# A change to a kernel

A Trainium2 kernel in raw Bass. Each change is traced through the code before it is run; then its result is given, and at the end why.

## The inputs

From the reference program:

~~~python
kernel_name = 'mk_gnn_preln_d4_gnn_r8_1a58f6'
~~~

The reference program's inputs, by name, type and shape:

~~~text
x: float32 [1250, 512]
src: int32 [40000]
dst: int32 [40000]
edge_attr_20: float32 [40000, 20]
edge_attr_4: float32 [40000, 4]
edge_type_32: int32 [40000]
edge_weight: float32 [40000]
edge_weight1: float32 [40000, 1]
L0_gnn_bases: float32 [8, 512, 512]
L0_gnn_w_comp: float32 [32, 8]
L0_gnn_h_bias: float32 [512]
L1_gnn_W1: float32 [512, 512]
L1_gnn_b1: float32 [512]
L1_gnn_W2: float32 [512, 512]
L1_gnn_b2: float32 [512]
L2_gnn_w_in2f_s: float32 [128, 32]
L2_gnn_w_in2f_v: float32 [128, 32]
L2_gnn_W1: float32 [20, 32]
L2_gnn_b1: float32 [32]
L2_gnn_W2: float32 [32, 192]
L2_gnn_b2: float32 [192]
L2_gnn_w_f2o1_s: float32 [64, 128]
L2_gnn_w_f2o1_v: float32 [64, 128]
L2_gnn_w_f2o2_s: float32 [128, 128]
L2_gnn_w_f2o2_v: float32 [128, 128]
L3_gnn_label: int32 [1]
L3_gnn_W1_l: float32 [512, 512]
L3_gnn_W1_r: float32 [512, 512]
L3_gnn_b1: float32 [512]
L3_gnn_W2_l: float32 [512, 512]
L3_gnn_W2_r: float32 [512, 512]
L3_gnn_b2: float32 [512]
~~~

## The kernel

This version passes the check below. Parts that the changes do not touch are left out, as marked.

~~~python
import concourse.bass as bass
from concourse import mybir
from contextlib import ExitStack
P = 128
NODES, FEAT, EDGES = 1250, 512, 40000
BLOCKS = -(-NODES // P)
LAST = NODES - (BLOCKS - 1) * P
HALF = BLOCKS // 2
KIN = FEAT // P
CHUNKS = 320
REAL_CHUNKS = -(-EDGES // P)
TAIL = EDGES - (REAL_CHUNKS - 1) * P
# ... lines 13 to 20 left out
QUAD = 4
# ... lines 22 to 56 left out
    def up(self):
        self.n = self.n + 1
        return 1
def graph_layers(nc, src, dst, dst_next, etype, norm, attr, x, bases, w_comp, h_bias, g_w1, g_b1, g_w2, g_b2,
# ... lines 61 to 71 left out
    with ctx:
        def sb(scope, name, shape, dt):
            return scope.enter_context(nc.sbuf_tensor(name, shape, dt))
        def sem(name):
            return ctx.enter_context(nc.semaphore(name))
        ident = sb(ctx, "ident", [P, P], f32)
        ones = sb(ctx, "ones", [P, P], f32)
        below = sb(ctx, "below", [P, P], bf16)
        ones_b = sb(ctx, "ones_b", [P, P], bf16)
# ... lines 81 to 97 left out
        deg = sb(ctx, "deg", [P, BLOCKS], f32)
        dis = sb(ctx, "dis", [P, BLOCKS], f32)
        inv = sb(ctx, "inv", [P, BLOCKS], f32)
        epsb = sb(ctx, "epsb", [P, 1], f32)
        iota_w = sb(ctx, "iota_w", [P, WIN], f32)
        sized_i = sb(ctx, "sized_i", [P, 2], i32)
        one_off = sb(ctx, "one_off", [P, 2], f32)
        turn = sb(ctx, "turn", [P, 2], f32)
        z_scope = ExitStack()
        z = sb(z_scope, "z", [P, KIN, BASES, DSTP], f32)
        zk = [z[:, k, :, :].rearrange("p b d -> p (b d)") for k in range(KIN)]
        x_in = zk[KIN - 1][:, 0:BLOCKS * FEAT].rearrange("p (n f) -> p n f", f=FEAT)
        coef_scope = ExitStack()
        coef = sb(coef_scope, "coef", [P, CHUNKS, BASES], f32)
        offs = sb(coef_scope, "offs", [P, CHUNKS], f16)
        part = ExitStack()
        gath = sb(part, "gath", [P, RING, FEAT], f32)
        idx = sb(part, "idx", [P, 2, 2 * RING], i32)
        hit = sb(part, "hit", [P, 2, QUAD, WIN], f32)
        shared = ExitStack()
        et_i = sb(shared, "et_i", [QUAD * SLICES, ETS * P], i32)
        shared.close()
        shared = ExitStack()
        et_1 = sb(shared, "et_1", [P, 2, ETS * P], bf16)
        shared.close()
        spread = sb(part, "spread", [P, 2, QUAD, BASES, WIN], f32)
        et_b = sb(part, "et_b", [QUAD * SLICES, ETS * P], bf16)
        et_sel = sb(part, "et_sel", [QUAD * SLICES, SLICES, QUAD, RELS], bf16)
        norm_f = sb(part, "norm_f", [P, CHUNKS], f32)
        wc_blk = sb(part, "wc_blk", [P, QUAD * BASES], f32)
        wc_part = sb(part, "wc_part", [P, 3, QUAD * BASES], bf16)
        rel_id = sb(part, "rel_id", [P, 1], f32)
        pid = sb(part, "pid", [P, 1], f32)
        pid_i = sb(part, "pid_i", [P, 2], i32)
        inside = sb(part, "inside", [P, 1], f32)
        near_n = sb(part, "near_n", [P, BLOCKS + 1 + HALF], f32)
        near_b = sb(part, "near_b", [1, BLOCKS + 2 + HALF], f32)
        part.close()
        tmp_a, tmp_b, tmp_i = gath[:, 7, 0:CHUNKS], gath[:, 6, 0:CHUNKS], gath[:, 5, 0:CHUNKS].bitcast(i32)
        win_f, col_id = gath[0:1, 4, 0:CHUNKS], gath[:, 3, 0:P]
        near_hot = gath[:, 0, :].bitcast(bf16)[:, 0:BLOCKS * NEAR_CHUNKS].rearrange("p (s t) -> p s t", s=BLOCKS)
        next_i, rising = gath[:, 2, 0:CHUNKS].bitcast(i32), gath[:, 1, 0:CHUNKS]
        coef_scope.close()
        part = ExitStack()
        cnt = sb(part, "cnt", [P, BLOCKS, DSTP], u16)
        xt = sb(part, "xt", [P, 2, FEAT], f32)
        hot_s = sb(part, "hot_s", [P, PAIRS, 2, P], f16)
        hot_d = sb(part, "hot_d", [P, QUAD, AWIN], f16)
        base_t = sb(part, "base_t", [P, KIN, FEAT], f32)
        att = sb(part, "att", [P, 2, QUAD, ROW], f32)
        part.close()
        z_scope.close()
        cnt_f = cnt[:, :, :].rearrange("p s d -> p (s d)").bitcast(f32)
        sort_t = base_t[:, :, :].rearrange("p k f -> p (k f)")
        zero_t = att[:, 0, :, :].rearrange("p c w -> p (c w)")
        src_neg = src_i[:, :].bitcast(f32)
        run_sum, place, blk_f, slot_f, blk_i, in_blk = (sort_t[:, CHUNKS * i:CHUNKS * (i + 1)] for i in range(6))
        blk_i, in_blk = blk_i.bitcast(i32), in_blk[:, 0:CHUNKS // 2].bitcast(bf16)
        x_low = [z[:, 2, 0:KIN, m * P:(m + 1) * P] for m in range(HALF)]
        x_add = [z[:, 1, 0:KIN, m * P:(m + 1) * P] for m in range(HALF)]
        bias0 = z[:, 2, 5, 0:FEAT]
        deg_part = [z[:, 3, 0, 0:HALF * P], z[:, 3, 1, 0:NODES - HALF * P]]
        x_high = [z[:, 0, j, 0:FEAT] for j in range(5)]
        late = ExitStack()
        shared = ExitStack()
        adj_any = sb(shared, "adj_any", [P, BLOCKS, NODES], f32)
        shared.close()
        adj = sb(late, "adj", [P, BLOCKS, NODES], f32r)
        xs = sb(late, "xs", [P, BLOCKS, FEAT], f32)
        shared = ExitStack()
        u = sb(shared, "u", [P, RING, QUAD + 1, P], f32)
        shared.close()
        hs = sb(late, "hs", [P, BLOCKS, FEAT], f32r)
        ht = sb(late, "ht", [P, KIN, NODES], f32)
        shared = ExitStack()
# ... lines 173 to 180 stand in the diff
        sw = sb(late, "sw", [P, QUAD, HID], f32)
        yr = sb(late, "yr", [P, 2, QUAD * QUAD, 4], f32)
        msg = sb(late, "msg", [P, 2, QUAD, MSG], f32)
        hot = sb(late, "hot", [P, 2, QUAD, P], f32)
        soft = sb(late, "soft", [P, 2, QUAD * P], f32)
        hid = sb(late, "hid", [P, 2, QUAD * P], f32)
        wa = sb(late, "wa", [P, KIN, FEAT], f32)
        seg_i = sb(late, "seg_i", [1, PLACES], i32)
        wb = sb(late, "wb", [P, KIN, FEAT], f32)
        b_a = sb(late, "b_a", [P, FEAT], f32)
        b_b = sb(late, "b_b", [P, FEAT], f32)
        ws_t = sb(late, "ws_t", [P, HID], f32)
        wv_t = sb(late, "wv_t", [P, HID], f32)
        at = sb(late, "at", [P, 2, QUAD, QUAD, ROW], f32)
        agg = sb(late, "agg", [P, BLOCKS * MSG], f32)
        flat = sb(late, "flat", [P, 14 * P], f32)
        low = sb(late, "low", [P, 2, FEAT], f32)
        src_of = sb(late, "src_of", [P, 2, QUAD * QUAD, 1], i32)
        at_t = sb(late, "at_t", [P, QUAD * P], f32)
        iota_h = sb(late, "iota_h", [P, P], f32)
        w1_blk = sb(late, "w1_blk", [P, P], f32)
# ... lines 202 to 208 stand in the diff
        row_neg = sb(late, "row_neg", [P, 1], f32)
        seg_k = sb(late, "seg_k", [1, BLOCKS], f32)
        late.close()
        seg_f, seg_g = (t[0:1, 0:PLACES] for t in (at_t, flat))
        os_t, ov_t, qs_t, qv_t = (flat[:, P * i:P * (i + 1)] for i in range(4))
        agg_t = flat[:, 4 * P:8 * P].rearrange("p (a j n) -> p a j n", a=2, j=2)
        ssp = flat[:, 8 * P:14 * P].rearrange("p (a j n) -> p a j n", a=2, j=3)
        sv_t = at[:, :, :, :, :].rearrange("p a s c w -> p a s (c w)")
        u_out = agg[:, BLOCKS * P:2 * BLOCKS * P].rearrange("p (n f) -> p n f", f=P)
        w1_t = [xt[:, 0, :], xt[:, 1, :], z[:, 3, 4, 0:FEAT], z[:, 3, 5, 0:FEAT]]
        ps_all = ctx.enter_context(nc.psum_tensor("ps", [P, 8, 512], f32))
        ps = [ps_all[:, i, :] for i in range(8)]
        acc = ps_all[:, 3:8, :].rearrange("p i n -> p (i n)")
        def semaphores(names):
            return [sem(n) for n in names.split()]
        ld_tab, ld_wc, ld_bias, st_h, st_zero, ld_w12, st_u, ld_mp, ld_mq, ld_x1 = semaphores(
            "ld_tab ld_wc ld_bias st_h st_zero ld_w12 st_u ld_mp ld_mq ld_x1")
        ld_x = semaphores("ld_xp0 ld_xp1 ld_xp2 ld_xp3 ld_xp4")
        ld_et, ld_norm, row_ok, sel_ok, et_ok, et_pe, wc_ok, wc_up, wc_low = semaphores(
            "ld_et ld_norm row_ok sel_ok et_ok et_pe wc_ok wc_up wc_low")
        ld_base = semaphores("ld_base0 ld_base1 ld_base2 ld_base3")
        ld_xl, ld_xz, ld_xh, st_x = semaphores("ld_xl ld_xz ld_xh st_x")
        ld_att, st_att = semaphores("ld_att0 ld_att1"), semaphores("st_att0 st_att1")
        ld_at = semaphores("ld_at0 ld_at1")
        st_o = semaphores("st_o0 st_o1")
        gathered = [sem(f"gathered{i}") for i in range(RING)]
        u_in = [sem(f"u_in{i}") for i in range(RING)]
        const, zero_ok, cnt_in, hit_ok, g_o, ga_o, z_zero, z_zero_a, et_hot, win_out, win_pe, cnt_pe, coef_pe, coef_ok, fit_ok = semaphores(
            "const zero_ok cnt_in hit_ok g_o ga_o z_zero z_zero_a et_hot win_out win_pe cnt_pe coef_pe coef_ok fit_ok")
        src_ok, hot_abs, hot_src = semaphores("src_ok hot_abs hot_src")
        ln_stat, ln_std, ln_rs, ln_h = semaphores("ln_stat ln_std ln_rs ln_h")
        idx_ok, spread_ok, z_pe, z_add = semaphores("idx_ok spread_ok z_pe z_add")
        g_idx, g_gath, g_spread, g_pe, g_add, edges_done = semaphores(
            "g_idx g_gath g_spread g_pe g_add edges_done")
        in_ok, rank_pe, rank_ok, cnt_zero = semaphores("in_ok rank_pe rank_ok cnt_zero")
        hot_ok, a_pe, a_add, ga_hot, ga_pe, ga_add, cnt_done = semaphores(
            "hot_ok a_pe a_add ga_hot ga_pe ga_add cnt_done")
        tile_pe, half_pe, o_free, o_done, att_ok = semaphores(
            "tile_pe half_pe o_free o_done att_ok")
        adj_act, adj_ok, deg_pe, deg_ok, deg_sq, dis_ok, bias_ok, low_ok = semaphores(
            "adj_act adj_ok deg_pe deg_ok deg_sq dis_ok bias_ok low_ok")
        h_row, tr_pe, ht_ok, lin_pe, hi_ok, agg_pe, pr_pe, out_ok = semaphores(
            "h_row tr_pe ht_ok lin_pe hi_ok agg_pe pr_pe out_ok")
        u_pe, u_ev, t_pe, t_act, h_pe, h_act, h_ok, w_pe, y_ok, p_ok, v_ok, m_ok, m_pe, agg_ok, pre_ok = semaphores(
            "u_pe u_ev t_pe t_act h_pe h_act h_ok w_pe y_ok p_ok v_ok m_ok m_pe agg_ok pre_ok")
        q_t, q_ev, q_o, q_act, q_ok, q_pe, q_x = semaphores("q_t q_ev q_o q_act q_ok q_pe q_x")
        dve_o, act_o = semaphores("dve_o act_o")
        at_free, near_pe, near_ev = semaphores("at_free near_pe near_ev")
        ld_w1, ld_mu, ld_w3, ld_w4, ld_w5, ld_next, split_ok = semaphores("ld_w1 ld_mu ld_w3 ld_w4 ld_w5 ld_next split_ok")
        TURN = (5, 4)
        OCT = 2 * QUAD
        OCTS = REAL_CHUNKS // OCT
        LAST_ORDER = [HALF - 1, 0, 1, 2, 3]
        RANK_QUAD, SLOT_QUAD, SLOT_STEPS = 2, 2 + 2 * BLOCKS, 13
        CLEARED = BLOCKS * DSTP // 4
        TILES = BASES * KIN
        EARLY, LOWER, UPPER = JOINS[3], JOINS[HALF], JOINS[HALF] + TILES
        BASE_CHUNK, PER_CHUNK = 4 * (SLOT_QUAD + 4) + 4, (21, 50)
        COUNT_FROM = 8
        assert JOINS[1] + TILES == EARLY and LOWER == EARLY + TILES and REAL_CHUNKS == OCTS * OCT + 1
        def tile_of(s):
            return s % TILES if s < LOWER else s - LOWER
        def users(s):
            return [n for n in range(BLOCKS) if JOINS[n] <= s < JOINS[n] + TILES]
        ORDERED = [(s, n) for s in range(UPPER - KIN) for n in users(s)]
        EARLY_N = len([s for s, n in ORDERED if s < EARLY])
        COUNTED = len(ORDERED) - EARLY_N - COUNT_FROM
        def counted(i):
            return max(0, min(REAL_CHUNKS, (i + 1 - COUNT_FROM) * REAL_CHUNKS // COUNTED))
        def due(c):
            return max(0, min(EARLY_N, (c + 1 - BASE_CHUNK) * PER_CHUNK[0] // PER_CHUNK[1]))
        def tile_end(s):
            return len([1 for t, n in ORDERED if t <= s]) - EARLY_N - 1
        LOW_OCT, LOW_STEP = counted(tile_end(LOWER + 6)) // OCT + 1, 2
# ... lines 283 to 319 left out
        def _(sp):
# ... lines 321 to 336 left out
            for i in range(FILLS):
                sp.wait_ge(rank_pe, i + 1)
                sp.dma_start(slots[i * SLOTS // FILLS:(i + 1) * SLOTS // FILLS, :].rearrange(
                                 "(p a r) c -> p a (r c)", p=P, r=ZROW // ROW),
                             zero_t.unsqueeze(1).broadcast_to([P, SLOTS * ROW // P // FILLS // ZROW, ZROW]))\
# ... lines 342 to 397 left out
        def _(act):
# ... lines 399 to 537 left out
            for n in range(BLOCKS + 2):
# ... lines 539 to 543 left out
                if n >= 2:
# ... lines 545 to 547 left out
                    nc.scalar.activation(u_out[0:r, m, :], ps[6 + m % 2][0:r, 0:P], ACT.Copy, scale=scale_b)\
                        .then_inc(u_ev, 1)
                    act.wait_ge(u_ev, m + 1)
                    act.dma_start(u_rows[m * P:m * P + r, :], u_out[0:r, m, :]).then_inc(st_u, 16)
            def radial(st, r, par, s8):
                if more(r + 1) and s8 % QUAD == 2:
# ... lines 554 to 556 left out
                    nc.scalar.activation(hot_u[:, :], at_t[:, :], ACT.Relu, bias=1.0, scale=-1.0).then_inc(near_ev, 1)
# ... lines 558 to 646 left out
        def _(pool):
# ... lines 648 to 657 left out
            nc.gpsimd.memset(ones_b[:, :], 1.0)
# ... lines 659 to 767 left out
        def _(pe):
            mm = nc.tensor.matmul
            pe.wait_ge(const, 2)
            pe.wait_ge(win_out, 1)
            mm(ps[5][:, 0:CHUNKS], ones[0:1, :], win_f, start=True, stop=True).then_inc(win_pe, 1)
            pe.wait_ge(cnt_in, 1)
            mm(ps[6][0:1, 0:1], inside[:, 0:1], ones[:, 0:1], start=True, stop=True).then_inc(cnt_pe, 1)
            def spread_types(i):
                j, half = i // 2, i % 2
                mm(ps[3 + half][:, :], et_sel[:, j, :, :].rearrange("p q r -> p (q r)"), et_b[:, half * 4 * P:(half + 1) * 4 * P],
# ... lines 778 to 783 left out
            for i in range(2 * SLICES):
                j, half = i // 2, i % 2
                if i == BLOCKS:
                    pe.wait_ge(cnt_in, 3)
                    mm(ps[6][0:1, 1:BLOCKS + 2 + HALF], ones[:, 0:1], near_n[:, :], start=True, stop=True).then_inc(cnt_pe, 1)
# ... lines 789 to 791 left out
                for g in range(half * ETS // 2, (half + 1) * ETS // 2):
                    for w in range(3):
                        last = mm(ps[j % 3][:, g * QUAD * BASES:(g + 1) * QUAD * BASES],
# ... lines 795 to 801 left out
            def add_edges(bank, h_slot, s_of):
                for k in range(KIN):
                    last = mm(bank[:, k * P:(k + 1) * P], gath[:, h_slot, k * P:(k + 1) * P],
# ... lines 805 to 813 left out
            def rank(k):
                if k == 0:
                    mm(ps[7][:, 0:1], ones[0:1, :], fit_f[:, :], start=True, stop=True)
                pe.wait_ge(in_ok, k + 1)
                mm(ps[5][:, 0:CHUNKS], below[:, :], in_blk, start=True, stop=True)
                mm(ps[6][:, 0:CHUNKS], ones_b[:, :], in_blk, start=True, stop=True).then_inc(rank_pe, 1)
            def product_of(t, n):
                k, b = tile_of(t) % KIN, tile_of(t) // KIN
                return mm(ps[BANKS[n]][0:rows(n), :], z[:, k, b, n * P:n * P + rows(n)], base_t[:, k, :],
# ... lines 823 to 857 left out
            def layers(upper, lower, graph, near):
                def transpose_rows(q, n, vectors=False):
# ... lines 860 to 863 left out
                    for k in range(KIN):
                        part = h[:, k - 1 + P:FEAT:3] if vectors and k else h[:, k * P:(k + 1) * P]
                        last = nc.tensor.transpose(bank[:, k * P:k * P + r], part, ident[0:r, 0:r])
                    last.then_inc(tr_pe, 1)
                def product(p, q, n, w):
                    r = rows(n)
                    pe.wait_ge(ht_ok, q + 1)
                    after(pe, split_ok, p - 1)
                    for k in range(KIN):
                        last = mm(ps[6 + p % 2][0:r, :], ht[:, k, n * P:n * P + r], w[k], start=(k == 0), stop=(k == KIN - 1))
                    last.then_inc(lin_pe, 1)
                def aggregate(lap, n, bank, order=range(BLOCKS)):
                    r = rows(n)
                    for i, s in enumerate(order):
                        if n == 0:
                            if lap == 0:
                                pe.wait_ge(adj_ok, i + 1)
                            pe.wait_ge(split_ok, lap * BLOCKS + (UPPER_FIRST.index(s) if lap == 0 else i) + 1)
                        for part in (upper, lower):
                            last = mm(bank[0:r, :], graph[0:rows(s), s, n * P:n * P + r], part[0:rows(s), s, :],
                                      start=(i == 0 and part is upper), stop=(i == BLOCKS - 1 and part is lower))
                    last.then_inc(agg_pe, 1)
                def weight(t):
                    return [t[:, k, :] for k in range(KIN)]
                for i in range(BLOCKS + 1):
                    if i < BLOCKS:
                        if i == 1:
                            pe.wait_ge(o_done, HALF + 1)
                        transpose_rows(i, UPPER_FIRST[i])
                    if i == 1:
                        pe.wait_ge(ld_w1, 16 * KIN)
                    if i == 2:
                        pe.wait_ge(deg_ok, 1)
                    if i:
                        product(i - 1, i - 1, UPPER_FIRST[i - 1], w1_t)
                pe.wait_ge(o_done, BLOCKS)
                for n in range(BLOCKS):
                    after(pe, out_ok, n - 3)
                    aggregate(0, n, ps[n % 4], ADJ_ORDER)
                    if n:
                        transpose_rows(BLOCKS + n - 1, n - 1)
                pe.wait_ge(ld_w12, 48)
                for n in range(BLOCKS):
                    product(BLOCKS + n, BLOCKS + n, n, weight(wb))
                    if n == 0:
                        transpose_rows(2 * BLOCKS - 1, BLOCKS - 1)
                def u_product(n):
                    r = rows(n)
                    pe.wait_ge(ht_ok, 2 * BLOCKS + n + 1)
                    if n == 0:
                        pe.wait_ge(split_ok, 2 * BLOCKS)
                    after(pe, u_ev, n - 1)
                    for j in range(4):
                        last = mm(ps[6 + n % 2][0:r, j * HID:(j + 1) * HID], ht[:, j, n * P:n * P + r],
                                  (ws_t if j == 0 else wv_t)[:, :], start=True, stop=True)
                    last.then_inc(u_pe, 1)
                for n in range(BLOCKS + 2):
                    if n < BLOCKS:
                        after(pe, out_ok, BLOCKS + n - 3)
                        aggregate(1, n, ps[(BLOCKS + n) % 4])
                    if n == 2:
                        pe.wait_ge(ld_mu, 32)
                    if 1 <= n < BLOCKS + 1:
                        transpose_rows(2 * BLOCKS + n - 1, n - 1, vectors=True)
                    if n >= 2:
                        u_product(n - 2)
                def load_places(ap):
                    return nc.values_load_multi_w_load_instructions(
                        ap, engines=[mybir.EngineType.PE], min_val=0, max_val=MSG * (BLOCKS - 1),
                        skip_runtime_bounds_check_because="counted on the chip")[1]
                def message(st, r, par, s8):
                    if more(r + 1) and s8 % QUAD == 2:
                        pe.wait_ge(y_ok, r + 2)
                        pe.wait_ge(act_o, 3 * (r + 1) + 1)
                        for q in range(QUAD):
                            last = mm(ps[2][:, q * P:(q + 1) * P], dst_b[:, q, :].broadcast_to([P, P]), ident_b[:, :],
                                      start=True, stop=True)
                        last.then_inc(near_pe, 1)
# ... lines 942 to 957 stand in the diff
                    if more(r + 1) and s8 % QUAD == 0:
                        rpar = (s8 // QUAD + 1) % 2
                        pe.wait_ge(ld_at[rpar], loaded(r + 1, rpar))
                        after(pe, t_act, r + 1)
                        after(pe, h_act, r + 1)
                        after(pe, near_ev, 2 * (r + 1))
                        for q in range(QUAD):
                            last = nc.tensor.transpose(ps[2][:, q * P:(q + 1) * P],
                                                       at[:, rpar, q, :, :].rearrange("p c w -> p (c w)"), ident[:, :])
                        last.then_inc(t_pe, 1)
                    if more(r + 1) and s8 % QUAD == 1:
                        pe.wait_ge(t_act, r + 2)
                        after(pe, h_act, r + 1)
                        mm(ps[2][:, :], w1_blk[:, :], at_t[:, :], start=True, stop=True).then_inc(h_pe, 1)
                    if valid(st):
                        if near:
                            own = min(st // SELF, BLOCKS - 1) * MSG if isinstance(st, int) else (st - s8) * (MSG // SELF)
                            place = [own] + list(load_places(seg_i[0:1, bass.ds(st * QUAD + 1, QUAD - 1)]))
                        else:
                            place = load_places(seg_i[0:1, bass.ds(st * QUAD, QUAD)])
                        pe.wait_ge(m_ok, st + 1)
                        for c in range(QUAD):
                            last = mm(acc[:, bass.ds(place[c], MSG)], hot[:, par, c, :], msg[:, par, c, :], start=False, stop=False)
                        last.then_inc(m_pe, 1)
                pe.wait_ge(out_ok, 2 * BLOCKS)
                message(*FIRST_BODY)
                pe.wait_ge(ld_mp, 16 * 13)
                pe.wait_ge(pre_ok, 4)
                pe.wait_ge(u_ev, BLOCKS)
                for i in range(3, 8):
                    mm(ps[i], ones_b[0:1, :], agg[0:1, 0:256].bitcast(bf16), start=True, stop=False)
                message_steps(pe, message, 1 - QUAD)
                for i in range(3, 8):
                    last = mm(ps[i], ones_b[0:1, :], agg[0:1, 0:256].bitcast(bf16), start=False, stop=True)
                last.then_inc(m_pe, 1)
                pe.wait_ge(ld_mq, 16 * 5)
                pe.wait_ge(agg_ok, HALF)
                pe.wait_ge(q_x, 1)
                for n in range(-2, BLOCKS + 3):
                    if n + 2 < BLOCKS:
                        m = n + 2
                        r = rows(m)
                        after(pe, q_ev, m)
                        for j in range(2):
                            last = nc.tensor.transpose(ps[0][:, j * P:j * P + r],
                                                       agg[0:r, m * MSG + j * P:m * MSG + (j + 1) * P], ident[0:r, 0:r])
                        last.then_inc(q_t, 1)
                    if 0 <= n + 1 < BLOCKS:
                        m = n + 1
                        r = rows(m)
                        pe.wait_ge(q_ev, m + 1)
                        after(pe, q_act, m)
                        mm(ps[1][:, 0:r], os_t[0:2 * HID, :], agg_t[0:2 * HID, m % 2, 0, 0:r], start=True, stop=True)
                        for c in (1, 0, 2):
                            h = slice(2 * HID * (1 - c % 2), 2 * HID * (2 - c % 2))
                            last = mm(ps[1 if c % 2 else 2][:, (c + 1) * P:(c + 1) * P + r], ov_t[h, :],
                                      agg_t[h, m % 2, (c + 1) // 2, 0:r], start=True, stop=True)
                        last.then_inc(q_o, 1)
                    if 0 <= n < BLOCKS:
                        r = rows(n)
                        pe.wait_ge(q_ok, n + 1)
                        after(pe, q_x, n + 1)
                        mm(ps[3][0:r, 0:P], sv_t[:, n % 2, 0, 0:r], qs_t, start=True, stop=True)
                        for c in range(3):
                            last = mm(ps[3][0:r, (c + 1) * P:(c + 2) * P], sv_t[:, n % 2, c + 1, 0:r], qv_t,
                                      start=True, stop=True)
                        last.then_inc(q_pe, 1)
                    if 0 <= n - 2 < BLOCKS:
                        transpose_rows(3 * BLOCKS + n - 2, n - 2)
                    if n == 3:
                        pe.wait_ge(ld_w3, 64)
                    if 0 <= n - 3 < BLOCKS:
                        product(2 * BLOCKS + n - 3, 3 * BLOCKS + n - 3, n - 3, weight(wa))
                for lap in (2, 3):
# ... lines 1032 to 1041 left out
                    for n in range(BLOCKS):
# ... lines 1043 to 1045 left out
                        for k in range(KIN):
                            last = mm(ps[2 + n % 2][0:r, :], ht[:, k, n * P:n * P + r], wb[:, k, :],
# ... lines 1048 to 1051 left out
            def count(t):
# ... lines 1053 to 1059 left out
                mm(ps[5 + t % 2 * 2][:, 0:AWIN], hot_s[:, t // 2 % PAIRS, t % 2, :], hot_d[:, t % QUAD, :], start=True, stop=True)\
                    .then_inc(a_pe, 1)
            def degrees():
                pe.wait_ge(cnt_done, 1)
                for n in range(BLOCKS):
                    r = rows(n)
                    part_of, a = deg_part[n // HALF], n % HALF * P
                    last = mm(ps[7][0:r, n:n + 1], part_of[:, a:a + r], ones[:, 0:1], start=True, stop=True)
# ... lines 1068 to 1086 left out
            with pe.Else():
# ... lines 1088 to 1092 left out
                with pe.Fori(0, REAL_CHUNKS) as c:
                    with pe.Fori(0, WINDOWS) as k:
                        pe.wait_ge(ga_hot, c * WINDOWS + k + 1)
                        mm(ps[5][:, 0:AWIN], hot_d[:, 1, 0:P], hot_d[:, 0, :], start=True, stop=True).then_inc(ga_pe, 1)
# ... lines 1097 to 1099 left out
        def _(dve):
# ... lines 1101 to 1129 left out
            v.tensor_scalar(ident[:, :], col_id, pid[:, :], None, ALU.is_equal)
# ... lines 1131 to 1146 left out
            v.tensor_tensor(tmp_a, dst_i[:, :], ps[5][:, 0:CHUNKS], ALU.subtract).then_inc(dve_o, n_v.up())
# ... lines 1148 to 1174 left out
            def split_weights():
                dve.wait_ge(wc_up, 1)
                v.tensor_tensor(wc_blk[:, :], wc_blk[:, :], wc_part[:, 0, :], ALU.subtract).then_inc(wc_low, 1)
            def split_rest():
                dve.wait_ge(wc_low, 1)
                dve.wait_ge(wc_up, 2)
                v.tensor_tensor(wc_part[:, 2, :], wc_blk[:, :], wc_part[:, 1, :], ALU.subtract).then_inc(wc_ok, 1)
                dve.wait_ge(ld_norm, 16)
            def coefficients(i):
# ... lines 1184 to 1190 left out
                if j and half:
                    c = slice((j - 1) * ETS * QUAD, j * ETS * QUAD)
                    dve.wait_ge(coef_pe, 2 * j)
                    v.tensor_tensor(coef[:, c, :],
                                    ps[(j - 1) % 3][:, 0:ETS * QUAD * BASES].rearrange("p (t b) -> p t b", b=BASES),
                                    norm_f[:, c].unsqueeze(2).broadcast_to([P, ETS * QUAD, BASES]), ALU.mult)\
# ... lines 1197 to 1209 left out
            v.tensor_tensor(near_hot, tmp_i[:, 0:NEAR_CHUNKS].unsqueeze(1).broadcast_to([P, BLOCKS, NEAR_CHUNKS]),
                            iota_w[:, 0:BLOCKS].unsqueeze(2).broadcast_to([P, BLOCKS, NEAR_CHUNKS]), ALU.is_equal)\
# ... lines 1212 to 1233 left out
            def make_hit(g, par):
                v.tensor_tensor(hit[:, par, :, :], iota_w[:, :].unsqueeze(1).broadcast_to([P, QUAD, WIN]),
                                offs[:, bass.ds(g * QUAD, QUAD)].unsqueeze(2).broadcast_to([P, QUAD, WIN]),
                                ALU.is_equal).then_inc(hit_ok, 1)
            def make_spread(g, par):
                dve.wait_ge(hit_ok, g + 1)
                v.tensor_tensor(spread[:, par, :, :, :],
                                hit[:, par, :, :].unsqueeze(2).broadcast_to([P, QUAD, BASES, WIN]),
                                coef[:, bass.ds(g * QUAD, QUAD), :].unsqueeze(3).broadcast_to([P, QUAD, BASES, WIN]),
# ... lines 1243 to 1273 left out
            def rank_step(k, i):
# ... lines 1275 to 1285 left out
                if i == 5:
                    dve.wait_ge(dve_o, n_v.n)
                    v.scalar_tensor_tensor(sized_i[:, 0:1], run_sum[:, CHUNKS - 1:CHUNKS], P - 1.0, start_k[:, k:k + 1],
                                           ALU.add, ALU.subtract).then_inc(dve_o, n_v.up())
# ... lines 1290 to 1304 left out
            def slot_step(i):
# ... lines 1306 to 1324 left out
                if i == 7:
                    v.scalar_tensor_tensor(nth, nth, float(QUAD), chunk, ALU.mult, ALU.subtract).then_inc(dve_o, n_v.up())
# ... lines 1327 to 1375 left out
            with dve.Else():
                v.memset(turn[:, 0:1], 0.0).then_inc(g_add, 1)
                with dve.Fori(0, REAL_CHUNKS) as c:
                    v.tensor_scalar(one_off[:, 0:1], dst_i[:, bass.ds(c, 1)], 0.0, None, ALU.add).then_inc(g_o, 1)
                    with dve.Fori(0, WINDOWS) as k:
# ... lines 1381 to 1384 left out
                        v.tensor_tensor(spread[:, 0, 0, :, :],
                                        hit[:, 0, 0, :].unsqueeze(1).broadcast_to([P, BASES, WIN]),
                                        coef[:, bass.ds(c, 1), :].rearrange("p t b -> p (t b)").unsqueeze(2)
                                        .broadcast_to([P, BASES, WIN]), ALU.mult).then_inc(g_spread, 1)
# ... lines 1389 to 1428 left out
            def layers(graph, near):
                n_v.n = shared_waits
                def lower_part(p, n, scale=None):
# ... lines 1432 to 1434 left out
                    if scale is None:
                        v.tensor_tensor(hl[0:r, n, :], bank, up, ALU.subtract).then_inc(split_ok, 1)
                    else:
                        v.scalar_tensor_tensor(hl[0:r, n, :], bank, scale, up, ALU.mult, ALU.subtract).then_inc(split_ok, 1)
# ... lines 1439 to 1461 left out
                    if i == 3:
                        degrees()
                    if i == 7:
                        dve.wait_ge(deg_sq, 1)
                        v.reciprocal(dis[:, :], dis[:, :]).then_inc(dis_ok, 1)
                        dve.wait_ge(dis_ok, 1)
                    if i >= 8:
                        lower_part(i - 8, UPPER_FIRST[i - 8], scaled(UPPER_FIRST[i - 8]))
                layernorm(1, xs, taken, between=early_lower, order=UPPER_FIRST)
                for s in range(HALF):
                    above = UPPER_FIRST[s]
                    r = rows(above)
                    dve.wait_ge(adj_act, s + 1)
                    if not near:
                        v.tensor_copy(graph[:, above, :], cnt[:, above, 0:NODES]).then_inc(dve_o, n_v.up())
                        dve.wait_ge(dve_o, n_v.n)
                    diag = graph[0:r, above, above * P:above * P + r]
                    v.tensor_tensor(diag, diag.bitcast(f32), ident[0:r, 0:r], ALU.add).then_inc(adj_ok, 1)
                    v.tensor_copy(graph[:, s, :], cnt[:, s, 0:NODES]).then_inc(dve_o, n_v.up())
                    lower_part(HALF + s, UPPER_FIRST[HALF + s], scaled(UPPER_FIRST[HALF + s]))
                    dve.wait_ge(dve_o, n_v.n)
                    diag = graph[0:P, s, s * P:(s + 1) * P]
                    v.tensor_tensor(diag, diag.bitcast(f32), ident[:, :], ALU.add).then_inc(adj_ok, 1)
                def add_bias(read):
                    dve.wait_ge(h_row, read)
                    for n in range(BLOCKS):
                        r = rows(n)
                        last = v.tensor_tensor(xs[0:r, n, :], xs[0:r, n, :], b_b[0:r, :], ALU.add)
                    last.then_inc(dve_o, n_v.up())
                    dve.wait_ge(dve_o, n_v.n)
                dve.wait_ge(ld_w12, 48)
                add_bias(BLOCKS)
                for n in range(BLOCKS):
                    r = rows(n)
                    dve.wait_ge(agg_pe, n + 1)
                    after(dve, h_row, BLOCKS + n - 1 if n >= 2 else 0)
                    v.scalar_tensor_tensor(low[0:r, n % 2, :], ps[n % 4][0:r, :], scaled(n), b_a[0:r, :], ALU.mult, ALU.add)\
                        .then_inc(out_ok, 1)
                v.tensor_scalar(seg_k[:, :], start_k[0:1, 0:BLOCKS], 1.0 / PACK, None, ALU.mult).then_inc(dve_o, n_v.up())
                dve.wait_ge(dve_o, n_v.n)
                if near:
                    v.scalar_tensor_tensor(seg_k[:, :], iota_w[0:1, 0:BLOCKS], -float(SELF), seg_k[:, :], ALU.mult, ALU.add)
                v.memset(seg_g, 1.0).then_inc(dve_o, n_v.up())
                dve.wait_ge(dve_o, n_v.n)
                if near:
                    v.memset(seg_g.rearrange("p (s c) -> p s c", c=QUAD)[:, :, 0:1], 0.0).then_inc(dve_o, n_v.up())
                    dve.wait_ge(dve_o, n_v.n)
                v.tensor_tensor_scan(seg_f, ones[0:1, 0:1].to_broadcast([1, PLACES]), seg_g, -0.5 - OFFSET / PACK,
                                     ALU.mult, ALU.add).then_inc(dve_o, n_v.up())
                dve.wait_ge(dve_o, n_v.n)
                v.memset(seg_g, 0.0).then_inc(dve_o, n_v.up())
                for k in range(1, BLOCKS):
                    dve.wait_ge(dve_o, n_v.n)
                    v.scalar_tensor_tensor(seg_g, seg_f, seg_k[0:1, k:k + 1], seg_g, ALU.is_ge, ALU.add)\
                        .then_inc(dve_o, n_v.up())
                    lower_part(BLOCKS + k - 1, k - 1, scaled(k - 1))
                dve.wait_ge(dve_o, n_v.n)
                v.tensor_scalar(seg_i[:, :], seg_g, float(MSG), None, ALU.mult).then_inc(dve_o, n_v.up())
                lower_part(2 * BLOCKS - 1, BLOCKS - 1, scaled(BLOCKS - 1))
                def second(n):
                    r = rows(n)
                    dve.wait_ge(agg_pe, BLOCKS + n + 1)
                    v.scalar_tensor_tensor(xs[0:r, n, :], ps[(BLOCKS + n) % 4][0:r, :], scaled(n), xs[0:r, n, :],
                                           ALU.mult, ALU.add).then_inc(out_ok, 1)
                    dve.wait_ge(out_ok, BLOCKS + n + 1)
                for n in range(BLOCKS):
                    r = rows(n)
                    second(n)
                    v.bn_stats(stat6[0:r, n, :], xs[0:r, n, :]).then_inc(dve_o, n_v.up())
                    dve.wait_ge(dve_o, n_v.n)
                    v.bn_aggr(mv[0:r, n, :], stat6[0:r, n, :]).then_inc(ln_stat, 1)
                    dve.wait_ge(ln_std, 2 * BLOCKS + n + 1)
                    v.reciprocal(rstd[0:r, n:n + 1], std[0:r, n:n + 1]).then_inc(dve_o, n_v.up())
                    dve.wait_ge(dve_o, n_v.n)
                    v.scalar_tensor_tensor(nmr[0:r, n:n + 1], mv[0:r, n, 0:1], -1.0, rstd[0:r, n:n + 1],
# ... lines 1537 to 1542 stand in the diff
                dve.wait_ge(dve_o, n_v.n)
                v.tensor_copy(b2_p[:, 1, :], left).then_inc(dve_o, n_v.up())
# ... lines 1545 to 1554 stand in the diff
                v.tensor_copy(ident_b[:, :], ident[:, :])
# ... lines 1556 to 1563 stand in the diff
                    last = v.tensor_tensor(diag, diag.bitcast(f32), ident[0:rows(n), 0:rows(n)], ALU.subtract)
                last.then_inc(adj_ok, 1)
                def slot_words(rpar, a, b):
                    return at[:, rpar, :, :, :].rearrange("p s c w -> p (s c) w")[:, :, a:b]
                def messages(st, r, par, s8):
                    first = 0 if near else 1
                    us = u[:, s8, first:first + QUAD, 0:HID]
                    uv = u[:, s8, first:first + QUAD, HID:P].rearrange("p c (y f) -> p c y f", y=3)
                    out_v = msg[:, par, :, 2 * HID:MSG].rearrange("p c (y f) -> p c y f", y=3)
                    w = ps[par][:, :].rearrange("p (c w) -> p c w", c=QUAD)
                    rpar, q = s8 // QUAD % 2, s8 % QUAD * QUAD
                    y = yr[:, rpar, q:q + QUAD, 1:4].unsqueeze(3).broadcast_to([P, QUAD, 3, HID])
                    dve.wait_ge(y_ok, r + 1)
                    after(dve, m_ok, st)
                    if near:
                        dve.wait_ge(near_ev, 2 * (r + 1))
                    dve.wait_ge(u_in[s8], lap_u(st, s8, QUAD - 1 if near else QUAD))
                    v.tensor_tensor(vy[:, :, :, :], uv, y, ALU.mult).then_inc(v_ok, 1)
                    after(dve, m_pe, st - 1)
                    v.tensor_tensor(hot[:, par, :, :], iota_h[:, :].unsqueeze(1).broadcast_to([P, QUAD, P]),
                                    src_of[:, rpar, q:q + QUAD, :].broadcast_to([P, QUAD, P]), ALU.is_equal)
                    dve.wait_ge(v_ok, st * 4 + 1)
                    v.tensor_tensor(v_sum[:, :, :], vy[:, :, 0, :], vy[:, :, 1, :], ALU.add).then_inc(v_ok, 1)
                    dve.wait_ge(p_ok, st + 1)
                    v.tensor_tensor(out_v[:, :, :, HID:2 * HID],
                                    py[:, par, :, HID:2 * HID].unsqueeze(2).broadcast_to([P, QUAD, 3, HID]), uv, ALU.mult)
                    dve.wait_ge(v_ok, st * 4 + 2)
                    v.tensor_tensor(v_sum[:, :, :], v_sum[:, :, :], vy[:, :, 2, :], ALU.add).then_inc(v_ok, 1)
                    v.tensor_tensor(sw[:, :, :], w[:, :, 3 * HID:P], us, ALU.mult).then_inc(v_ok, 1)
                    v.tensor_tensor(msg[:, par, :, 0:HID], py[:, par, :, 0:HID], us, ALU.mult)
                    dve.wait_ge(v_ok, st * 4 + 3)
                    v.tensor_tensor(msg[:, par, :, HID:2 * HID], w[:, :, 2 * HID:3 * HID], v_sum[:, :, :], ALU.mult)
                    dve.wait_ge(v_ok, st * 4 + 4)
                    v.tensor_tensor(out_v[:, :, :, 0:HID], sw[:, :, :].unsqueeze(2).broadcast_to([P, QUAD, 3, HID]), y,
                                    ALU.mult).then_inc(m_ok, 1)
                def message(st, r, par, s8):
                    rpar = (s8 // QUAD + 1) % 2
                    if more(r + 1) and s8 % QUAD == 3:
                        dve.wait_ge(h_act, r + 2)
                        after(dve, w_pe, st - QUAD + 1)
                        v.scalar_tensor_tensor(hid[:, rpar, :], soft[:, 0, :], -LOG2, soft[:, 1, :],
                                               ALU.add, ALU.add).then_inc(h_ok, 1)
                    if valid(st):
                        messages(st, r, par, s8)
                    if more(r + 1) and s8 % QUAD == 0:
                        dve.wait_ge(ld_at[rpar], loaded(r + 1, rpar))
                        after(dve, near_pe, 2 * (r + 1) - 1)
                        v.tensor_copy(dst_b[:, :, :], at[:, rpar, :, 0, DSTC:DSTC + 1].bitcast(i32))
                        if not isinstance(r, int) or r >= 1:
                            dve.wait_ge(m_ok, st)
                            dve.wait_ge(p_ok, st)
                        v.tensor_scalar(src_of[:, rpar, :, :], slot_words(rpar, SRCC, SRCC + 1).bitcast(i32), P - 1, None,
                                        ALU.bitwise_and)
                        v.tensor_tensor(yr[:, rpar, :, :], slot_words(rpar, YCOL, YCOL + 4),
                                        slot_words(rpar, RCUT, RCUT + 1).broadcast_to([P, QUAD * QUAD, 4]), ALU.mult)\
                            .then_inc(y_ok, 1)
                message_steps(dve, message)
                dve.wait_ge(m_pe, STEPS + 1)
                for i in range(1, HALF, 2):
                    v.tensor_copy(agg[:, i * 512:(i + 1) * 512], ps[3 + i]).then_inc(agg_ok, 1)
                dve.wait_ge(ld_mq, 16 * 5)
                v.tensor_scalar(os_t[HID:2 * HID, :], os_t[HID:2 * HID, :], IS3, None, ALU.mult).then_inc(q_x, 1)
                for n in range(-1, BLOCKS + 4):
                    if 0 <= n - 1 < BLOCKS:
                        m, r = n - 1, rows(n - 1)
                        dve.wait_ge(ln_std, 3 * BLOCKS + m + 1)
                        v.scalar_tensor_tensor(nmr[0:r, m:m + 1], mv[0:r, m, 0:1], -1.0, rstd[0:r, m:m + 1],
                                               ALU.mult, ALU.mult).then_inc(ln_rs, 1)
                    if n + 1 < BLOCKS:
                        m, r = n + 1, rows(n + 1)
                        dve.wait_ge(q_act, m + 1)
                        after(dve, q_pe, m - 1)
                        v.scalar_tensor_tensor(sv_t[:, m % 2, 0, 0:r], ssp[:, m % 2, 0, 0:r], -LOG2, ssp[:, m % 2, 2, 0:r],
                                               ALU.add, ALU.add).then_inc(q_ok, 1)
                    if 0 <= n < BLOCKS:
# ... lines 1639 to 1759 left out
~~~

## The check

Each version is built for the chip and then run in the instruction-level simulator with its race detector on. The run must end, and the outputs must be finite and agree with the reference within bounds. A version can fail by a data race, a semaphore race, a deadlock, NaN or inf, wrong values, a read of memory that it has not written, or a refusal by the build. The simulator fills memory that was never written with NaN and refuses most reads of bytes that still belong to an earlier tile. The race detector takes semaphore waits and drains, with what follows from them, as order. Queue order serves between TensorE's matmuls and transposes, except in the row-tile case below; on another engine it does not order a compute instruction's write after an earlier compute instruction's read, whatever the distance. It also counts as data races, when nothing orders them, two engines on one PSUM bank and 32-partition quadrant, reads included; two matmuls from different row tiles of one tiling mode into one bank and quadrant; and two Pool instructions in which different Q7 cores both read or both write the same 16 partitions, the cores being counted from each operand's start partition. A wait on an engine's compute instruction covers its earlier compute instructions. Most reads of SBUF or PSUM bytes last written under another tensor's name are refused, padding included.

## Change 1, to the kernel above

~~~diff
--- before.py
+++ after.py
@@ -173,8 +173,9 @@
         hl = sb(shared, "hl", [P, BLOCKS, FEAT], f32r)
         hr = sb(shared, "hr", [P, RING_H, FEAT], f32)
         shared.close()
-        hot_u = sb(late, "hot_u", [P, QUAD * P], f32r)
-        u_near = sb(late, "u_near", [P, 2, P], f32r)
+        hot_u = sb(late, "hot_u", [P, QUAD * P], bf16)
+        u_near = sb(late, "u_near", [P, 3, P], bf16)
+        u_left = sb(late, "u_left", [P, 320], f32)
         py = sb(late, "py", [P, 2, QUAD, 2 * HID], f32)
         vy = sb(late, "vy", [P, QUAD, 3, HID], f32)
         v_sum = sb(late, "v_sum", [P, QUAD, HID], f32)
@@ -202,7 +203,7 @@
         w2_blk = sb(late, "w2_blk", [P, QUAD * P], f32)
         b1_c = sb(late, "b1_c", [P, 1], f32)
         b2_f = sb(late, "b2_f", [3, 2, P], f32)
-        b2_r = sb(late, "b2_r", [3, P], bf16)
+        b2_r = sb(late, "b2_r", [P, P], bf16)
         b2_p = sb(late, "b2_p", [3, 3, P], bf16)
         ident_b = sb(late, "ident_b", [P, P], bf16)
         dst_b = sb(late, "dst_b", [P, QUAD, 1], bf16)
@@ -942,16 +943,16 @@
                     if more(r + 1) and s8 % QUAD == 3:
                         pe.wait_ge(near_ev, 2 * (r + 1) + 1)
                         for q in range(QUAD):
-                            for part in range(2):
+                            for part in range(3):
                                 last = mm(ps[2][:, q * P:(q + 1) * P], hot_u[:, q * P:(q + 1) * P], u_near[:, part, :],
-                                          start=(part == 0), stop=(part == 1))
+                                          start=(part == 0), stop=(part == 2))
                         last.then_inc(near_pe, 1)
                     if valid(st + 1):
                         rn, rpar = (r + (s8 + 1) // QUAD - s8 // QUAD, (s8 + 1) // QUAD % 2)
                         pe.wait_ge(h_ok, rn + 1)
                         after(pe, m_ok, st)
                         q = (s8 + 1) % QUAD
-                        mm(ps[1 - par][:, :], ones_b[0:3, :], b2_r[:, :].unsqueeze(1).broadcast_to([3, QUAD, P]),
+                        mm(ps[1 - par][:, :], ones_b[:, :], b2_r[:, :].unsqueeze(1).broadcast_to([P, QUAD, P]),
                            start=True, stop=False)
                         mm(ps[1 - par][:, :], hid[:, rpar, q * P:(q + 1) * P], w2_blk[:, :], start=False, stop=True)\
                             .then_inc(w_pe, 1)
@@ -1537,6 +1538,7 @@
                                            ALU.mult, ALU.mult).then_inc(ln_rs, 1)
                 dve.wait_ge(ld_mp, 16 * 13)
                 b2, left = b2_f[:, 0, :], b2_f[:, 1, :]
+                v.memset(b2_r[:, :], 0.0)
                 v.tensor_copy(b2_p[:, 0, :], b2).then_inc(dve_o, n_v.up())
                 dve.wait_ge(dve_o, n_v.n)
                 v.tensor_tensor(left, b2, b2_p[:, 0, :], ALU.subtract).then_inc(dve_o, n_v.up())
@@ -1545,10 +1547,10 @@
                 dve.wait_ge(dve_o, n_v.n)
                 v.tensor_tensor(b2_p[:, 2, :], left, b2_p[:, 1, :], ALU.subtract).then_inc(dve_o, n_v.up())
                 dve.wait_ge(dve_o, n_v.n)
-                v.tensor_scalar(b2_r[:, :], b2_p[:, 0, :], ident[0:3, 0:1], None, ALU.mult).then_inc(dve_o, n_v.up())
+                v.tensor_scalar(b2_r[0:3, :], b2_p[:, 0, :], ident[0:3, 0:1], None, ALU.mult).then_inc(dve_o, n_v.up())
                 for i in (1, 2):
                     dve.wait_ge(dve_o, n_v.n)
-                    v.scalar_tensor_tensor(b2_r[:, :], b2_p[:, i, :], ident[0:3, i:i + 1], b2_r[:, :], ALU.mult, ALU.add)\
+                    v.scalar_tensor_tensor(b2_r[0:3, :], b2_p[:, i, :], ident[0:3, i:i + 1], b2_r[0:3, :], ALU.mult, ALU.add)\
                         .then_inc(dve_o, n_v.up())
                 dve.wait_ge(dve_o, n_v.n)
                 dve.sem_inc(pre_ok, 1)
@@ -1556,8 +1558,11 @@
                 dve.wait_ge(u_ev, 1)
                 v.tensor_copy(u_near[:, 0, :], u_out[:, 0, :]).then_inc(pre_ok, 1)
                 dve.wait_ge(pre_ok, 2)
-                v.tensor_tensor(u_near[:, 1, :], u_out[:, 0, :], u_near[:, 0, :].bitcast(f32), ALU.subtract)\
-                    .then_inc(pre_ok, 1)
+                v.tensor_tensor(u_left[:, 0:P], u_out[:, 0, :], u_near[:, 0, :], ALU.subtract).then_inc(dve_o, n_v.up())
+                dve.wait_ge(dve_o, n_v.n)
+                v.tensor_copy(u_near[:, 1, :], u_left[:, 0:P]).then_inc(dve_o, n_v.up())
+                dve.wait_ge(dve_o, n_v.n)
+                v.tensor_tensor(u_near[:, 2, :], u_left[:, 0:P], u_near[:, 1, :], ALU.subtract).then_inc(pre_ok, 1)
                 v.memset(agg[0:1, 0:512], 0.0).then_inc(pre_ok, 1)
                 for n in range(BLOCKS):
                     diag = graph[0:rows(n), n, n * P:n * P + rows(n)]
~~~

### Trace

1. The diff, hunk by hunk.
 - Allocations: `hot_u` goes from f32r to bf16, `u_near` from [P,2,P] f32r to [P,3,P] bf16, and `u_left` [P,320] f32 is new.
 - `b2_r` goes from [3,P] to [P,P] bf16.
 - PE `message`, `s8 % QUAD == 3`: three matmuls per q into `ps[2]` instead of two, with `stop` at part 2.
 - PE bias matmul into `ps[1 - par]`: contraction over 128 rows instead of 3.
 - DVE: a memset of all of `b2_r`. The row construction is restricted to `b2_r[0:3]`.
 - DVE: the `u_near` split has three terms through `u_left`, with two more `dve_o` increments. `pre_ok` is still used.

2. Layout. Before: `hot_u` 512·4 = 2048 B and `u_near` 256·4 = 1024 B, together 3072 B. After: 512·2 = 1024, 384·2 = 768 and 320·4 = 1280, together 3072 B. Everything allocated after them keeps its address. `b2_r` takes 256 B per partition, and the allocator reserved those bytes on all partitions even when the tensor had 3 rows, so this does not move anything either. No growth in space.

3. Who owned these bytes before? `shared.close()` follows `hl` and `hr`, so `hot_u` starts where `hl` starts. With offsets from that point, `hot_u` is 0..1023, `u_near` 1024..1791, and the used part of `u_left` 1792..2303. These lie in `hl[:, 0, :]` (0..2047) and the head of `hl[:, 1, :]`. Could DVE now overwrite `hl` while PE still reads it? The last use of `hl` before the message phase is `aggregate(1, n)`, whose end is `last.then_inc(agg_pe, 1)`. DVE runs `second(n)` with `dve.wait_ge(agg_pe, BLOCKS + n + 1)`: 11 for n = 0, 15 for n = 4, 20 for n = 9. The `u_near` and `u_left` writes come after the n = 9 trip, and a wait on an engine's compute instruction covers its earlier compute instructions. Closed. DVE's own earlier writes to `hl` were consumed through `split_ok` by those PE aggregates, so they are ordered too.

4. Does ACT's `hot_u` write meet a new hazard? Its bytes are a subset of the old `hot_u` bytes and lie within one `hl` row, and its overwrite in the loop is paired with the same `near_pe` and `near_ev` counts. `near_pe` is incremented on `last`, which is now the part-2 matmul of q = 3. The earlier matmuls are covered, since the Trainium skill's TensorE page states that matmuls start and complete in program order. The count per round is still two: one at `s8 % QUAD == 2` and one at 3. Consumers with `2 * (r + 1)` style values therefore agree.

5. Is bf16 legal and exact for `hot_u`? ACT writes SBUF with `ACT.Relu, bias=1.0, scale=-1.0` over `at_t`. For integer distances this gives 1 at distance 0 and 0 elsewhere, both exact in bf16. The lines that fill `at_t` for this step are left out. The one-hot use shows the intent: `dst_b` broadcast against `ident_b`, then 1−|x|. Both matmul operands are now bf16, so no fp32/bf16 mix arises. The output goes to PSUM in fp32.

6. The three-term split by hand. `u_near[:, 0, :]` = bf16(u). `u_left` = u − part0, in fp32, exact. `u_near[:, 1, :]` = bf16(left). `u_near[:, 2, :]` = left − part1, rounded to bf16. Three 8-bit significands cover 24 bits, so the sum rebuilds u to about fp32. The one-hot picks one row, and the three products accumulate with `start=(part == 0)` and `stop=(part == 2)`. Does a `start` for q = 1 spoil q = 0 in the same bank? By the skill's PSUM page `first_mm` clears bits over the bank but not data, and q = 0 has already taken its three parts. It is not added to again. Values hold.

7. Waits in the split. `dve.sem_inc(pre_ok, 1)` makes 1. The copy of part 0 after `dve.wait_ge(u_ev, 1)` makes 2. `dve.wait_ge(pre_ok, 2)` precedes the read of part 0. The subtract into `u_left` increments `dve_o` and is waited on before the copy reads it. The copy into part 1 increments `dve_o` and is waited on before the last subtract reads part 1. The last subtract makes `pre_ok` 3 and the `agg` memset makes it 4. PE's `pe.wait_ge(pre_ok, 4)` is unchanged and reachable. `pre_ok` has DVE as its only printed incrementer.

8. Does the two-step growth of `dve_o` upset a constant? Printed waits use `n_v.n`, which `n_v.up()` advances by one per increment, so both move together. `layers` starts with `n_v.n = shared_waits`, and both calls for `near` would add the same two. PE's `act_o` wait is another semaphore. No printed line on another engine waits on `dve_o`; the left-out lines cannot be judged.

9. Does the `agg` memset hit `u_out`? `u_out` is `agg[:, 1280:2560]` and the memset covers columns 0..511 of row 0. They are disjoint. `u_out[:, 0, :]` is written by ACT for m = 0 with r = 128, so all partitions are written and `u_ev` 1 covers the read.

10. The `b2_r` memset. It carries no increment, and `b2_r[0:3, :]` is later overwritten by `tensor_scalar`. Is that write-after-write ordered? The next instruction, `v.tensor_copy(b2_p[:, 0, :], b2).then_inc(dve_o, ...)`, is waited on at once, and that wait covers the memset. Several more waits follow before the `tensor_scalar`. The in-place `scalar_tensor_tensor` passes each follow a wait.

11. New bytes touched: partitions 3..127 of `b2_r`. Who used that part of SBUF earlier? It lies deep in the `late` area, over an earlier tenant such as `cnt`, `xt` or their neighbours; the exact address needs constants that are left out. PE reads of `xt` through `w1_t`, of `hot_s` and of `base_t` precede the last `agg_pe` that DVE waited on. ACT's reads of `cnt` precede `adj_act`. `ident_b`, an all-partition tensor 768 B + 256 B further on (`b2_p` sits between), is written by DVE just after. The `att` source of the `slots` fills is read by DMA; its wait is left out, so its order is not shown here, though any overlap is also unshown.

12. Bias matmul values. `b2_r` row i for i < 3 holds part i of `b2`, because `ident[0:3, i:i + 1]` keeps only that row. Rows 3..127 are zero. `ones_b` is filled by `nc.gpsimd.memset(ones_b[:, :], 1.0)` over all partitions and lives in `ctx`, so it is not overlaid. The product ones(128×128)ᵀ·b2_r is the sum of the three parts on every output row, as before. No NaN times one can occur, since the memset covers every row. `[P, QUAD, P]` gives 512 columns, one bank.

13. Is `b2_r` ready for PE's first reader? `message(*FIRST_BODY)` runs before the `pre_ok` wait. The following call starts at `1 - QUAD` = −3, so the first body is step −4. `valid(st + 1)` is then asked of −3, which precedes the first real step, and the bias matmul is first reached at st = −1. The `hot_u` part at `s8 % QUAD == 3` is that same late step. Both come after `pe.wait_ge(pre_ok, 4)`. The definition of `FIRST_BODY` itself is left out.

14. After the messages, `hl` is reused. `u_left` has no reader after the last subtract of the split, which increments `pre_ok` ahead of PE's `pe.wait_ge(pre_ok, 4)`. `u_near` and `hot_u` reads on PE precede the `m_pe` count `STEPS + 1` that DVE waits for. Closed.

15. Weighing. No fault was found. The riskiest new access is the DVE write of `u_near` and `u_left` over `hl`, closed by `dve.wait_ge(agg_pe, BLOCKS + n + 1)` at n = 9. Next comes the wider `b2_r` write over earlier tenants, supported by the same wait but with its exact address unseen. The forecast is a pass.

Verdict before the run: it passes the check (chance of passing: 89 in 100).

### Result

The version passed the check. It also gave the right result on a Trainium2 chip.

## Why change 1 passed

A near version read memory that it had not written, or went out of bounds:

~~~text
RuntimeError: Attempt to read data for sbuf tensor wa (id: 81) accessed memory that's potentially conflicting with
  - hr (line 74, 
~~~

From that version to this one:

~~~diff
--- before.py
+++ after.py
@@ -176,5 +176,5 @@
         hot_u = sb(late, "hot_u", [P, QUAD * P], bf16)
         u_near = sb(late, "u_near", [P, 3, P], bf16)
-        u_left = sb(late, "u_left", [P, 2, P], f32)
+        u_left = sb(late, "u_left", [P, 320], f32)
         py = sb(late, "py", [P, 2, QUAD, 2 * HID], f32)
         vy = sb(late, "vy", [P, QUAD, 3, HID], f32)
@@ -1559,9 +1559,9 @@
                 v.tensor_copy(u_near[:, 0, :], u_out[:, 0, :]).then_inc(pre_ok, 1)
                 dve.wait_ge(pre_ok, 2)
-                v.tensor_tensor(u_left[:, 0, :], u_out[:, 0, :], u_near[:, 0, :], ALU.subtract).then_inc(dve_o, n_v.up())
+                v.tensor_tensor(u_left[:, 0:P], u_out[:, 0, :], u_near[:, 0, :], ALU.subtract).then_inc(dve_o, n_v.up())
                 dve.wait_ge(dve_o, n_v.n)
-                v.tensor_copy(u_near[:, 1, :], u_left[:, 0, :]).then_inc(dve_o, n_v.up())
+                v.tensor_copy(u_near[:, 1, :], u_left[:, 0:P]).then_inc(dve_o, n_v.up())
                 dve.wait_ge(dve_o, n_v.n)
-                v.tensor_tensor(u_near[:, 2, :], u_left[:, 0, :], u_near[:, 1, :], ALU.subtract).then_inc(pre_ok, 1)
+                v.tensor_tensor(u_near[:, 2, :], u_left[:, 0:P], u_near[:, 1, :], ALU.subtract).then_inc(pre_ok, 1)
                 v.memset(agg[0:1, 0:512], 0.0).then_inc(pre_ok, 1)
                 for n in range(BLOCKS):
~~~

The easiest place to break is the address of every tensor allocated after `u_near`. Before the change `hot_u` and `u_near` take 2048 + 1024 = 3072 B per partition. After it, `hot_u`, `u_near` and `u_left` take 1024 + 768 + 1280 = 3072 B. Only 512 B of `u_left` are used; the shape `[P, 320]` keeps the later addresses.

The near version had `u_left` as `[P, 2, P]`, 1024 B, a total of 2816 B, so everything later in `late` started 256 B lower. Its message says that a read of `wa` met bytes that conflict with `hr`. With HID = 32 and MSG = 256, as the slices imply, `wa` starts 28672 B after the start of `hl` in this version. `hl` takes 20480 B, so `hr` ends exactly there if `RING_H` is 4, a value that is not printed but is likely. In the near version `wa` starts at 28416, inside the last 256 B of `hr`.

The rule comes from the check: most reads of bytes last written under another tensor's name are refused. The load of `wa` and the writes of `hr` are left out, so their order is not shown. Two other orders hold by printed waits: `dve.wait_ge(agg_pe, BLOCKS + n + 1)` ahead of DVE's writes of `u_near` and `u_left` over `hl` (ACT's waits before its `hot_u` write are left out), and `pe.wait_ge(pre_ok, 4)` ahead of the `u_near` and `b2_r` reads in the message steps.

The trace in hindsight. The forecast was right. Step 2 decided it: 1024 + 768 + 1280 = 3072 B equals the old 2048 + 1024, and later addresses stay. It did not say which neighbours depend on this, and step 15 ranked the writes over `hl` as riskiest, while the near run shows `wa` against `hr`. Step 11 guessed at the earlier tenants of the wider `b2_r`, and step 13 rested on the unprinted `FIRST_BODY`. Steps 5 and 8 also leaned on left-out lines. The pass settles these doubts for the simulator, and the chip run gave the right result.

To carry over. When tensors in a stack-allocated scope with overlays are resized, add up the bytes before and after. If the total changes, even downwards, check each later tensor against the end of the closed overlay that shares its space.
